# A change to a kernel

A Trainium2 kernel in raw Bass. Each change is traced through the code before it is run; then its result is given, and at the end why.

## The inputs

From the reference program:

~~~python
kernel_name = 'mk_decoder_preln_d2_seqx_r8_7bdd04'
~~~

The reference program's inputs, by name, type and shape:

~~~text
x: float32 [2, 512, 128]
ctx_1024: float32 [2, 154, 128]
L0_attn_w_qkv: float32 [3072, 128]
L0_attn_w_out: float32 [128, 1024]
L0_xattn_Wq: float32 [128, 128]
L0_xattn_bq: float32 [128]
L0_xattn_Wk: float32 [128, 128]
L0_xattn_bk: float32 [128]
L0_xattn_Wv: float32 [128, 128]
L0_xattn_bv: float32 [128]
L0_xattn_Wo: float32 [128, 128]
L0_xattn_bo: float32 [128]
L0_ffn_w_gate: float32 [352, 128]
L0_ffn_w_up: float32 [352, 128]
L0_ffn_w_down: float32 [128, 352]
L1_attn_Wq: float32 [6, 128, 128]
L1_attn_bq: float32 [6, 128]
L1_attn_Wk: float32 [6, 128, 128]
L1_attn_bk: float32 [6, 128]
L1_attn_Wv: float32 [6, 128, 128]
L1_attn_bv: float32 [6, 128]
L1_attn_Wo: float32 [6, 128, 128]
L1_attn_bo: float32 [6, 128]
L1_attn_omega: float32 [6, 8, 8]
L1_attn_g1: float32 [6, 128]
L1_attn_be1: float32 [6, 128]
L1_attn_W1: float32 [6, 128, 512]
L1_attn_bf1: float32 [6, 512]
L1_attn_W2: float32 [6, 512, 128]
L1_attn_bf2: float32 [6, 128]
L1_attn_g2: float32 [6, 128]
L1_attn_be2: float32 [6, 128]
L1_xattn_Wq: float32 [128, 128]
L1_xattn_bq: float32 [128]
L1_xattn_Wk: float32 [128, 128]
L1_xattn_bk: float32 [128]
L1_xattn_Wv: float32 [128, 128]
L1_xattn_bv: float32 [128]
L1_xattn_Wo: float32 [128, 128]
L1_xattn_bo: float32 [128]
L1_ffn_Wqkv: float32 [6, 128, 3072]
L1_ffn_q_scale: float32 [6, 64]
L1_ffn_k_scale: float32 [6, 64]
L1_ffn_Wo: float32 [6, 1024, 128]
L1_ffn_ln_g: float32 [6, 128]
L1_ffn_ln_b: float32 [6, 128]
L1_ffn_W1: float32 [6, 128, 682]
L1_ffn_b1: float32 [6, 682]
L1_ffn_W2: float32 [6, 341, 128]
L1_ffn_b2: float32 [6, 128]
~~~

## The kernel

This version passes the check below. Parts that the changes do not touch are left out, as marked.

~~~python
import math
from contextlib import ExitStack, contextmanager
import concourse.bass as bass
from concourse import mybir
F32 = mybir.dt.float32
BF16 = mybir.dt.bfloat16
ALU = mybir.AluOpType
ACT = mybir.ActivationFunctionType
AX = mybir.AxisListType.X
B, T, C = 2, 512, 128
N = B * T
NT = T // 128
S = 154
SH = S // 2
H, D = 16, 64
NP = H // 2
WIN = 32
INNER = H * D
# ... lines 19 to 21 left out
HS, DS = 16, 8
# ... lines 23 to 26 left out
NEG = -1e30
STAGE = 6
LAST = 'ABCDEF'[STAGE - 1]
class Signal:
    every = []
# ... lines 32 to 42 stand in the diff
        if loop is None:
            return n
        per = self.book["per"].get(loop, 0)
        if Loop.now == loop:
            return Loop.reg * per + n if per else n
        return n + (LAYERS - 1) * per
    def at(self, key):
        loop, n = self.book["key"].get(key, (None, 1))
        return self.sem, self.value(loop, n)
# ... lines 52 to 54 left out
def layers(eng, name, trips=LAYERS):
    before = {s: s.n for s in Signal.every}
    with eng.Fori(0, trips) as reg:
# ... lines 58 to 60 left out
        if s.n != n:
            s.book["per"][name] = s.n - n
            s.n = n + trips * (s.n - n)
# ... lines 64 to 69 stand in the diff
        def sg(name):
            return Signal(book, name, c.enter_context(nc.semaphore(name)))
        def raw(name):
            return c.enter_context(nc.semaphore(name))
        ps = c.enter_context(nc.psum_tensor("ps", [128, 8, 512], F32))
        x = sb("x", [128, N])
# ... lines 76 to 82 stand in the diff
        sq = sb("sq", [128, B, T])
        rs = sb("rs", [128, B, T])
        xn = sb("xn", [128, B, T])
        big = sb("big", [128, 38000])
# ... lines 87 to 100 left out
        full = [sg(f"full{k}") for k in range(8)]
        free = [sg(f"free{k}") for k in range(8)]
        taken = [Signal(book, f"taken{k}", None) for k in range(8)]
        dve_step, act_step, pool_step = sg("dve_step"), sg("act_step"), sg("pool_step")
        const_in, stored = raw("const_in"), raw("stored")
        centred, squared, rooted, normed = sg("centred"), sg("squared"), sg("rooted"), sg("normed")
        x_new = sg("x_new")
        S_ = {}
        def take(pe, *banks):
            for k in banks:
                t = taken[k]
                per = t.book["per"].get(Loop.now, 0) if Loop.now else 0
                v = (Loop.reg * per + t.n) if per else t.n
                if t.n > 0:
                    pe.wait_ge(free[k].sem, v)
                t.mark()
# ... lines 117 to 122 stand in the diff
            if center:
                take(pe, bank)
                pe.matmul(ps[:, bank, :], mean_m[:, :], src, start=True, stop=True).then_inc(*full[bank].mark((key, b, "mean")))
            pe.wait_ge(*squared.at((key, b)))
            take(pe, bank)
            pe.matmul(ps[:, bank, :], mean_m[:, :], sq[:, b, :], start=True, stop=True).then_inc(*full[bank].mark((key, b, "var")))
        def norm_dve(dve, key, b, bank, src, center=True, out_=None):
            if center:
                dve.wait_ge(*full[bank].at((key, b, "mean")))
                dve.tensor_tensor(xc[:, b, :], src, ps[:, bank, :], ALU.subtract).then_inc(*centred.mark((key, b)))
                dve.wait_ge(*centred.at((key, b)))
            dve.wait_ge(*rooted.at((key, b)))
            dve.tensor_tensor(xn[:, b, :] if out_ is None else out_, xc[:, b, :] if center else src, rs[:, b, :],
                              ALU.mult).then_inc(*normed.mark((key, b)))
        def norm_act(act, key, b, bank, src, eps, center=True, wait=()):
            if center:
                act.wait_ge(*centred.at((key, b)))
                act.sem_inc(free[bank].mark()[0], 1)
                act.activation(sq[:, b, :], xc[:, b, :], ACT.Square).then_inc(*squared.mark((key, b)))
            else:
                for w in wait:
                    act.wait_ge(*w)
                act.activation(sq[:, b, :], src, ACT.Square).then_inc(*squared.mark((key, b)))
            act.wait_ge(*full[bank].at((key, b, "var")))
            step(act, act_step, act.activation(rs[:, b, :], ps[:, bank, :], ACT.Ln, bias=eps5[:, eps:eps + 1]))
            act.sem_inc(free[bank].mark()[0], 1)
            act.activation(rs[:, b, :], rs[:, b, :], ACT.Exp, scale=-0.5).then_inc(*rooted.mark((key, b)))
        ar = Area()
        Wqkv = ar(5, INNER)
        Wo = ar(NP, C)
        QT = ar(NP, T)
        KT = ar(NP, T)
        V = ar(NT, INNER)
# ... lines 156 to 169 stand in the diff
        b1 = ar(6)
# ... lines 171 to 250 stand in the diff
                    last = pe.matmul(ps[:, 6, :], Wo[:, p, :], OT[:, p, :], start=p == 0, stop=p == NP - 1)
# ... lines 252 to 404 stand in the diff
            else:
                pe.wait_ge(*shifted.at(("F1", b)))
        cols = lambda b: slice(T * b, T * b + T)
        fix = sb("fix", [128, 3100])
        fat = [0]
        def keep(*dims):
# ... lines 411 to 413 left out
            assert fat[0] <= 3100, fat[0]
# ... lines 415 to 437 left out
        PE_ = a2(HS, S)
# ... lines 439 to 452 left out
        qb = a2(3, 88)
        eg = a2(2, I0)
        q_ready, k_ready, vv_ready = sg("q_ready"), sg("k_ready"), sg("vv_ready")
# ... lines 456 to 464 stand in the diff
            pe.matmul(ps[:, 0, :], w[:, 0, :], xn[:, b, :], start=True, stop=True).then_inc(*full[0].mark((key, b, "q")))
            take(pe, 1)
            pe.matmul(ps[:, 1, 0:S], w[:, 1, :], ctxT[:, b, :], start=True, stop=True).then_inc(*full[1].mark((key, b, "k")))
            take(pe, 2)
            for hf in range(2):
                last = pe.matmul(ps[0:SH, 2, 128 * hf:128 * hf + 128], ctxT[:, b, SH * hf:SH * hf + SH], w[:, 2, :],
                                 start=True, stop=True)
            last.then_inc(*full[2].mark((key, b, "v")))
        def qkv_act(act, key, b, bias):
            act.wait_ge(*full[0].at((key, b, "q")))
            act.activation(qt, ps[:, 0, :], ACT.Identity, bias=bias[:, 0:1]).then_inc(*q_ready.mark((key, b)))
            read(act, 0, q_ready, (key, b))
            act.wait_ge(*full[1].at((key, b, "k")))
            act.activation(kt, ps[:, 1, 0:S], ACT.Identity, bias=bias[:, 1:2]).then_inc(*k_ready.mark((key, b)))
            read(act, 1, k_ready, (key, b))
            act.wait_ge(*full[2].at((key, b, "v")))
            src = ps[0:SH, 2, 0:256].rearrange("p (a c) -> p a c", a=2)
            if key == "B":
                ins = act.activation(vt[0:SH, :, :], src, ACT.Copy)
            else:
                src = ps[0:SH, 2, 0:256].rearrange("p (a d) -> p a d", d=DS)
                ins = act.activation(vt1.rearrange("p a (h d) -> p (a h) d", d=9)[0:SH, :, 0:DS], src, ACT.Copy)
            ins.then_inc(*vv_ready.mark((key, b)))
            read(act, 2, vv_ready, (key, b))
        def out_pe(pe, key, b, w, src, wait):
            pe.wait_ge(*wait)
            take(pe, 3)
            pe.matmul(ps[:, 3, :], w, src, start=True, stop=True).then_inc(*full[3].mark((key, b, "y")))
        def out_dve(dve, key, b, bias, bank=3):
            dve.wait_ge(*full[bank].at((key, b, "y")))
            dve.scalar_tensor_tensor(x[:, cols(b)], ps[:, bank, :], bias, x[:, cols(b)], ALU.add, ALU.add)\
                .then_inc(*x_new.mark((key, b)))
            read(dve, bank, x_new, (key, b))
        def b_pe(pe):
            for b in range(B):
                norm_pe(pe, "B1", b, b, x[:, cols(b)], wait=(x_new.at(("A", b)),))
# ... lines 501 to 527 left out
        def b_act(act):
            for b in range(B):
                norm_act(act, "B1", b, b, None, 0)
            for b in range(B):
                qkv_act(act, "B", b, Bb)
                for t in range(NT + 1):
# ... lines 534 to 537 left out
                    if t > 0:
# ... lines 539 to 541 left out
                        act.activation(pt2[0:SH, u % 2, 0:256], ps[0:SH, k, 0:256], ACT.Copy).then_inc(*b_turn.mark((b, u)))
                        read(act, k, b_turn, (b, u))
                act.wait_ge(*full[2].at(("B", b, "o")))
                act.activation(ctxo, ps[:, 2, :], ACT.Identity, bias=Bb[:, 2:3]).then_inc(*b_ctx.mark(("B", b)))
                read(act, 2, b_ctx, ("B", b))
        def b_dve(dve):
            for b in range(B):
                norm_dve(dve, "B1", b, b, x[:, cols(b)])
            for b in range(B):
                for t in range(NT + 1):
                    if t < NT:
# ... lines 553 to 558 left out
                        for r in range(TOPK // 8):
                            src = sc_[:, i, :] if r == 0 else rem[:, i, :]
# ... lines 561 to 747 left out
        def e_act(act):
            for b in range(B):
                norm_act(act, "E1", b, b, None, 0)
            for b in range(B):
                qkv_act(act, "E", b, Eb)
                for t in range(NT):
                    for h in range(HS):
# ... lines 755 to 758 left out
                        ins = act.activation(PE_[:, h, :], ps[:, k, S * j:S * j + S], ACT.Exp, bias=mx[:, 1, h:h + 1], scale=DS ** -0.5)
# ... lines 760 to 833 left out
        def d_pe_layer(pe, L):
            pe.wait_ge(d_loaded, L * (16 * 7) + 16 * 7)
            pe.wait_ge(*d_om.at("om"))
            for b in range(B):
# ... lines 838 to 855 left out
                for ch in range(3):
                    take(pe, ch)
                    sl = slice(128 * ch, 128 * ch + 128)
# ... lines 859 to 869 left out
                for ch in range(NT):
                    sl = slice(128 * ch, 128 * ch + 128)
# ... lines 872 to 972 left out
        def d_dve_layer(dve, L):
# ... lines 974 to 977 left out
            for b in range(B):
                dve.wait_ge(*d_om.at("om"))
                dve.sem_inc(d_in.mark(b)[0], 1)
                for ch in range(3):
                    k = 3 + ch
                    dve.wait_ge(*full[k].at(("D", b, "st", ch)))
                    ins = dve.tensor_tensor(st[:, ch, :], ps[:, k, 0:144], own, ALU.mult)
                    if ch > 0:
                        step(dve, dve_step, ins)
                        ins = dve.tensor_tensor(st[:, ch, :], st[:, ch - 1, :], st[:, ch, :], ALU.add)
# ... lines 988 to 1029 left out
                dve.tensor_tensor(x[:, cols(b)], x[:, cols(b)], o[:, cols(b)], ALU.add).then_inc(*x_new.mark(("D", b)))
# ... lines 1031 to 1049 left out
        def f_pe_layer(pe, L):
# ... lines 1051 to 1055 left out
            for b in range(B):
                pe.wait_ge(*affine.at(("F", b)))
                for i, (c0, m) in enumerate(DIC):
                    for j in range(2):
                        k = 2 * i + j
                        take(pe, k)
                        pe.matmul(ps[0:m, k, :], W1[:, DI * j + c0:DI * j + c0 + m], xn[:, b, :], start=True, stop=True)\
                            .then_inc(*full[k].mark(("F", b, "f", k)))
# ... lines 1064 to 1067 left out
                last.then_inc(*full[6].mark(("F", b, "f2")))
        def f_pe(pe):
            for b in range(B):
                norm_pe(pe, "F0", b, b, x[:, cols(b)], wait=(x_new.at(("E", b)),))
# ... lines 1072 to 1074 left out
        def f_act_layer(act, L):
# ... lines 1076 to 1078 left out
            for b in range(B):
                act.wait_ge(*normed.at(("F1", b)))
                act.activation(xn[:, b, :], xn[:, b, :], ACT.Identity, bias=lng[:, 1:2], scale=lng[:, 0:1]).then_inc(*affine.mark(("F", b)))
            for b in range(B):
                for i, (c0, m) in enumerate(DIC):
                    k = 2 * i + 1
                    act.wait_ge(*full[k].at(("F", b, "f", k)))
                    if b == 1:
                        act.wait_ge(*f_mul.at((0, i)))
                    act.activation(fg[0:m, i, :], ps[0:m, k, :], ACT.Gelu, bias=b1[0:m, 3 + i:4 + i]).then_inc(*gg.mark((b, i)))
# ... lines 1089 to 1101 left out
        def f_dve_layer(dve, L):
            dve.wait_ge(fa_loaded, L * 48 + 48)
            for j in range(4):
                ins = dve.tensor_scalar(tab[:, j, :], tab0[:, j, :], scl[:, j:j + 1], None, ALU.mult)
# ... lines 1106 to 1109 left out
            for b in range(B):
                dve.wait_ge(*x_new.at(("F", b)))
# ... lines 1112 to 1116 left out
            for b in range(B):
                for i, (c0, m) in enumerate(DIC):
                    k = 2 * i
                    dve.wait_ge(*full[k].at(("F", b, "f", k)))
                    dve.wait_ge(*gg.at((b, i)))
                    if b == 1:
                        dve.wait_ge(*full[6].at(("F", 0, "f2")))
# ... lines 1124 to 1126 left out
                dve.wait_ge(*full[6].at(("F", b, "f2")))
                dve.scalar_tensor_tensor(x[:, cols(b)], ps[:, 6, :], lng[:, 2:3], x[:, cols(b)], ALU.add, ALU.add).then_inc(*x_new.mark(("Ff", b)))
                read(dve, 6, x_new, ("Ff", b))
            dve.sem_inc(f_used.mark("layer")[0], 1)
        def f_dve(dve):
            step(dve, dve_step, dve.memset(xsh[:, :, :], 0.0))
            step(dve, dve_step, dve.memset(P, 0.0))
            for b in range(B):
                norm_dve(dve, "F0", b, b, x[:, cols(b)])
                dve.tensor_copy(aside[:, b, :], x[:, cols(b)]).then_inc(*x_new.mark(("aside", b)))
                dve.wait_ge(*x_new.at(("aside", b)))
                dve.wait_ge(*normed.at(("F0", b)))
                dve.tensor_copy(x[:, cols(b)], xn[:, b, :]).then_inc(*x_new.mark(("F0", b)))
                dve.wait_ge(*x_new.at(("F0", b)))
            dve.wait_ge(f_const, 48)
            with layers(dve, "F") as L:
                f_dve_layer(dve, L)
            for b in range(B):
                dve.wait_ge(*x_new.at(("Ff", b)))
# ... lines 1146 to 1152 stand in the diff
        def ff_weights(sp, l):
            for dst, name in ((W1, "F_w1"), (W2.rearrange("p a b -> p (a b)"), "F_w2"), (b1, "F_b1"), (lng[:, 0:2], "F_ln"), (lng[:, 2:3], "F_b2")):
                sp.dma_start(dst, A[name][bass.ds(l * 128, 128), :]).then_inc(ff_loaded, 16)
        def f_sp(sp):
            sp.wait_ge(*x_new.at(("E", 1)))
            for dst, name in ((tab0, "tabF"), (seg, "seg"), (spread, "spread")):
                sp.dma_start(dst, A[name]).then_inc(f_const, 16)
            fa_weights(sp, 0)
            ff_weights(sp, 0)
            with layers(sp, "F", LAYERS - 1) as L:
                sp.wait_ge(*x_new.at(("F", 1)))
# ... lines 1164 to 1167 left out
        def load(eng, dst, src, sem):
            eng.dma_start(dst, src).then_inc(sem, 16)
        n_const = 18 * 16
        @block.sync
        def _(sp):
# ... lines 1173 to 1182 left out
            sp.wait_ge(*x_new.at((LAST if STAGE < 6 else "F_end", 1)))
# ... lines 1184 to 1186 left out
        def _(pe):
# ... lines 1188 to 1204 left out
        def _(act):
# ... lines 1206 to 1224 left out
        def _(dve):
# ... lines 1226 to 1231 left out
            attn_dve(dve, "A", False)
# ... lines 1233 to 1238 left out
            if STAGE >= 5:
                e_dve(dve)
            if STAGE >= 6:
# ... lines 1242 to 1248 stand in the diff
def swapped(w):
    w = w.reshape(*w.shape[:-1], H, 2, D // 2)
    return w[..., ::-1, :].reshape(*w.shape[:-3], INNER)
# ... lines 1252 to 1255 left out
def more(a, f, np):
# ... lines 1257 to 1263 left out
    for j, n in enumerate(("gate", "up")):
        for ch in range(3):
            part = f("L0_ffn_w_" + n)[128 * ch:128 * ch + 128]
# ... lines 1267 to 1289 left out
    a["F_wo"] = rows(g("Wo").reshape(L, NP, 128, C).transpose(0, 2, 1, 3).reshape(L, 128, NP * C))
    sw = lambda v: np.concatenate([v[:, D // 2:], v[:, :D // 2]], 1)
# ... lines 1292 to 1294 left out
    def parts(v):
        z = np.zeros((L, 3 * 128, v.shape[2]), np.float32)
        z[:, :DI] = v
        return z.reshape(L, 3, 128, -1).transpose(0, 2, 1, 3)
    a["F_w2"] = rows(parts(g("W2")).reshape(L, 128, 3 * C))
# ... lines 1300 to 1311 stand in the diff
    import concourse.bacc as bacc
    from concourse.bass_utils import run_bass_kernel_spmd as run
    f = lambda name: np.asarray(inp[name])
    a = {}
    a["x"] = f("x").reshape(N, C).T
    a["mean_m"] = np.full((128, 128), 1 / 128, np.float32)
    a["ident"] = np.eye(128, dtype=np.float32)
# ... lines 1319 to 1325 stand in the diff
    a["eps5"] = e
    half = np.arange(0, D, 2, dtype=np.float32)
    freqs = np.arange(T, dtype=np.float32)[:, None] * (1.0 / 10000.0 ** (half / D)).astype(np.float32)[None, :]
    cos, sin = np.cos(freqs).T, np.sin(freqs).T
    cos2 = np.concatenate([cos] * 4, 0)
    sin2 = np.concatenate([-sin, sin] * 2, 0)
    a["tab0"] = np.stack([cos2, sin2, cos2, sin2], 1).astype(np.float32)
    base = (half + 0.4 * D) / (1.4 * D)
    power = (np.arange(T, dtype=np.float32) - T // 2) / (WIN // 2)
    sc = (base[:, None] ** power[None, :]).astype(np.float32)
    sc = np.concatenate([sc] * 4, 0)
# ... lines 1337 to 1342 left out
    for turn in range(2):
        nc = bacc.Bacc("TRN2", target_bir_lowering=False, num_devices=1)
        A = {k: nc.dram_tensor(f"in_{k}", v.shape, mybir.dt.from_np(v.dtype), kind="ExternalInput").ap() for k, v in a.items()}
# ... lines 1346 to 1349 left out
~~~

## The check

Each version is built for the chip and then run in the instruction-level simulator with its race detector on. The run must end, and the outputs must be finite and agree with the reference within bounds. A version can fail by a data race, a semaphore race, a deadlock, NaN or inf, wrong values, a read of memory that it has not written, or a refusal by the build. The simulator fills memory that was never written with NaN and refuses most reads of bytes that still belong to an earlier tile.

## Change 1, to the kernel above

~~~diff
--- before.py
+++ after.py
@@ -32,11 +32,13 @@
     def __init__(self, book, name, sem):
         self.book = book.setdefault(name, {"key": {}, "per": {}})
         self.sem, self.name, self.n = sem, name, 0
-        self.loop = None
+        self.seen = set()
         Signal.every.append(self)
     def mark(self, key=None):
         self.n += 1
         if key is not None:
+            assert key not in self.seen, key
+            self.seen.add(key)
             self.book["key"][key] = (Loop.now, self.n)
         return self.sem, 1
     def value(self, loop, n):
@@ -64,6 +66,7 @@
     Loop.now = None
 def build(nc, A, out, book, stage=99):
     Signal.every = []
+    nc.disable_value_cache = True
     with ExitStack() as c:
         def sb(name, shape, dt=F32):
             return c.enter_context(nc.sbuf_tensor(name, shape, dt))
@@ -76,7 +79,7 @@
         mean_m = sb("mean_m", [128, 128])
         ident = sb("ident", [128, 128])
         identb = sb("identb", [128, 128], BF16)
-        band = sb("band", [128, 160], BF16)
+        band = sb("band", [128, 480], BF16)
         ones = sb("ones", [1, 128])
         eps5 = sb("eps5", [128, 4])
         xc = sb("xc", [128, B, T])
@@ -117,6 +120,9 @@
         def step(eng, sgn, ins, extra=None):
             ins.then_inc(*sgn.mark(("step", sgn.n)))
             eng.wait_ge(*sgn.at(("step", sgn.n - 1)))
+        def read(eng, bank, sgn, key):
+            eng.wait_ge(*sgn.at(key))
+            eng.sem_inc(free[bank].mark()[0], 1)
         def norm_pe(pe, key, b, bank, src, wait=(), center=True):
             for w in wait:
                 pe.wait_ge(*w)
@@ -156,14 +162,15 @@
         OT = ar(NP, T)
         tab0 = ar(4, T)
         tab = ar(4, T)
-        P = ar(2, 2, 256)
-        PT = ar(2, 2, 256)
+        P = ar(3, 4, 256)
+        PT = ar(2, 4, 128)
+        PTb = ar(2, 4, 32)
+        knr = ar(2, T)
         tmp = ar(4, T)
         sqh = ar(4, T)
-        rk = ar(T)
         rq = ar(NT, H)
-        seg = ar(NP, H)
-        spread = ar(NP, 128)
+        seg = ar(2)
+        spread = ar(128)
         scl = ar(4)
         W1 = ar(2 * DI)
         W2 = ar(3, C)
@@ -171,80 +178,84 @@
         fg = QT[:, 0:3, :]
         fh = QT[:, 3:6, :]
         lng = ar(3)
-        nm = sb("nm", [128, 2, 8])
+        nm = sb("nm", [128, 3, 16])
         QKV = ("q", "r", "k", "s")
         wsel = {"q": 0, "k": 1, "v": 2, "r": 3, "s": 4}
         roped, raised, v_ready, k_sq, q_sq = sg("roped"), sg("raised"), sg("v_ready"), sg("k_sq"), sg("q_sq")
         part1, part2 = sg("part1"), sg("part2")
         k_norm, q_norm, k_raised = sg("k_norm"), sg("q_norm"), sg("k_raised")
+        guarded, turned_b = sg("guarded"), sg("turned_b")
         topped, exped, scaled, turned, merged = sg("topped"), sg("exped"), sg("scaled"), sg("turned"), sg("merged")
         tabs_ready, gated, shifted = sg("tabs_ready"), sg("gated"), sg("shifted")
         attn_loaded, ffn_loaded = raw("attn_loaded"), raw("ffn_loaded")
+        UNITS = 2 * NP
+        def unit(u):
+            return u // 2, 2 * (u % 2), 2 * (u % 2)
         def attn_pe(pe, key, src, l2):
             for b in range(B):
                 src_ready(pe, key, b)
-                for p in range(NP):
-                    for j, w in enumerate(QKV):
-                        take(pe, j)
-                        pe.matmul(ps[:, j, :], Wqkv[:, wsel[w], 128 * p:128 * p + 128], src(b), start=True, stop=True)\
-                            .then_inc(*full[j].mark((key, b, p)))
+                for p in range(NP + 1):
+                    if p < NP:
+                        for j, w in enumerate(QKV):
+                            take(pe, j)
+                            pe.matmul(ps[:, j, :], Wqkv[:, wsel[w], 128 * p:128 * p + 128], src(b), start=True, stop=True)\
+                                .then_inc(*full[j].mark((key, b, p)))
+                        t, hf = p // 2, p % 2
+                        take(pe, 4)
+                        pe.matmul(ps[:, 4, :], src(b)[:, 128 * t:128 * t + 128], Wqkv[:, 2, 512 * hf:512 * hf + 512],
+                                  start=True, stop=True).then_inc(*full[4].mark((key, b, "v", p)))
                     if l2 and p > 0:
                         l2_pe(pe, key, b, p - 1)
-                if l2:
-                    l2_pe(pe, key, b, NP - 1)
-                for t in range(NT):
-                    for hf in range(2):
-                        take(pe, 4 + hf)
-                        pe.matmul(ps[:, 4 + hf, :], src(b)[:, 128 * t:128 * t + 128], Wqkv[:, 2, 512 * hf:512 * hf + 512],
-                                  start=True, stop=True).then_inc(*full[4 + hf].mark((key, b, "v", t)))
-                if l2:
-                    pe.wait_ge(*k_norm.at((key, b)))
-                    for p in range(NP):
-                        k = p % 4
-                        take(pe, k)
-                        pe.matmul(ps[:, k, :], spread[0:16, p, :], rk[0:16, :], start=True, stop=True)\
-                            .then_inc(*full[k].mark((key, b, "kn", p)))
-                units = [(p, t) for p in range(NP) for t in range(NT)]
-                for u in range(len(units) + 2):
-                    if u < len(units):
-                        p, t = units[u]
-                        sl = 2 * (u % 2)
-                        k0 = WIN if t == 0 else 0
-                        pe.wait_ge(*(k_raised if l2 else roped).at((key, b, p) if l2 else (key, b, p, "k")))
+                for u in range(UNITS + 3):
+                    if u < UNITS:
+                        p, t0, sl = unit(u)
                         pe.wait_ge(*roped.at((key, b, p, "q")))
+                        pe.wait_ge(*(k_raised.at((key, b, p)) if l2 else roped.at((key, b, p, "k"))))
                         take(pe, sl, sl + 1)
                         for h in range(2):
-                            pe.matmul(ps[:, sl + h, k0:160], identb[:, :], band[:, k0:160], start=True, stop=False)
-                            last = pe.matmul(ps[:, sl + h, k0:160], QT[64 * h:64 * h + 64, p, 128 * t:128 * t + 128],
-                                             KT[64 * h:64 * h + 64, p, 128 * t - WIN + k0:128 * t + 128],
-                                             start=False, stop=True)
-                            last.then_inc(*full[sl + h].mark((key, b, p, t)))
-                    if 1 <= u <= len(units):
-                        p, t = units[u - 1]
-                        pb, tb = (u - 1) % 2, 4 + (u - 1) % 2
-                        pe.wait_ge(*scaled.at((key, b, p, t)))
-                        take(pe, tb)
-                        for h in range(2):
+                            m0 = 0 if t0 == 0 else 160
+                            pe.matmul(ps[:, sl + h, 0:320], identb[:, :], band[:, m0:m0 + 320], start=True, stop=False)
+                        for i in range(2):
+                            t = t0 + i
+                            k0 = WIN if t == 0 else 0
+                            for h in range(2):
+                                last = pe.matmul(ps[:, sl + h, 160 * i + k0:160 * i + 160],
+                                                 QT[64 * h:64 * h + 64, p, 128 * t:128 * t + 128],
+                                                 KT[64 * h:64 * h + 64, p, 128 * t - WIN + k0:128 * t + 128],
+                                                 start=False, stop=i == 1)
+                                if i == 1:
+                                    last.then_inc(*full[sl + h].mark((key, b, "s", u)))
+                    if 0 <= u - 2 < UNITS:
+                        w = u - 2
+                        p, t0, _ = unit(w)
+                        tb = 4 + w % 2
+                        pe.wait_ge(*scaled.at((key, b, w)))
+                        take(pe, tb, 6)
+                        for j in range(4):
+                            last = pe.transpose(ps[:, tb, 128 * j:128 * j + 128], P[:, w % 3, j, 96 + WIN:256], ident[:, :])
+                        last.then_inc(*full[tb].mark((key, b, w)))
+                        for j in range(4):
+                            if t0 + j % 2 > 0:
+                                last = pe.transpose(ps[:, 6, 32 * j:32 * j + 32], P[0:32, w % 3, j, 0:128], ident[0:32, 0:32])
+                        last.then_inc(*full[6].mark((key, b, w)))
+                    if u >= 3:
+                        w = u - 3
+                        p, t0, _ = unit(w)
+                        pe.wait_ge(*turned.at((key, b, w)))
+                        pe.wait_ge(*turned_b.at((key, b, w)))
+                        if w == 0:
+                            pe.wait_ge(*v_ready.at((key, b, NP - 1)))
+                        if t0 == 0:
+                            take(pe, 7)
+                        for j in range(4):
+                            h, t = j // 2, t0 + j % 2
+                            f = 128 * p + 64 * h
+                            last = pe.matmul(ps[64 * h:64 * h + 64, 7, 128 * t:128 * t + 128], V[:, t, f:f + 64],
+                                             PT[:, w % 2, j, :], start=True, stop=t == 0)
                             if t > 0:
-                                pe.transpose(ps[:, tb, 256 * h:256 * h + 128], P[:, pb, h, 0:128], ident[:, :])
-                            last = pe.transpose(ps[:, tb, 256 * h + 128:256 * h + 256], P[:, pb, h, 128:256], ident[:, :])
-                        last.then_inc(*full[tb].mark((key, b, p, t)))
-                    if u >= 2:
-                        p, t = units[u - 2]
-                        pb, ob = u % 2, 6 + p % 2
-                        pe.wait_ge(*turned.at((key, b, p, t)))
-                        if t == 0:
-                            take(pe, ob)
-                            if p == 0:
-                                pe.wait_ge(*v_ready.at((key, b, NT - 1)))
-                        for h in range(2):
-                            o = ps[64 * h:64 * h + 64, ob, 128 * t:128 * t + 128]
-                            f = 128 * p + 64 * h
-                            last = pe.matmul(o, V[:, t, f:f + 64], PT[:, pb, h, 128:256], start=True, stop=t == 0)
-                            if t > 0:
-                                last = pe.matmul(o, V[96:128, t - 1, f:f + 64], PT[96:128, pb, h, 0:128],
-                                                 start=False, stop=True, tile_position=(96, 64 * h))
-                        last.then_inc(*full[ob].mark((key, b, p, t)))
+                                last = pe.matmul(ps[64 * h:64 * h + 64, 7, 128 * t:128 * t + 32], V[96:128, t - 1, f:f + 64],
+                                                 PTb[96:128, w % 2, j, :], start=False, stop=True, tile_position=(96, 64 * h))
+                        last.then_inc(*full[7].mark((key, b, w)))
                 take(pe, 6)
                 for p in range(NP):
                     pe.wait_ge(*merged.at((key, b, p)))
@@ -252,153 +263,148 @@
                 last.then_inc(*full[6].mark((key, b, "y")))
         def l2_pe(pe, key, b, p):
             pe.wait_ge(*k_sq.at((key, b, p)))
+            take(pe, 5)
+            pe.matmul(ps[:, 5, :], spread[:, :], sqh[:, 2 + p % 2, :], start=True, stop=True).then_inc(*full[5].mark((key, b, "ssk", p)))
+            pe.wait_ge(*q_sq.at((key, b, p)))
             if p == 0:
-                take(pe, 6, 7)
-            m = pe.matmul(ps[0:16, 6, :], seg[:, p, :], sqh[:, 2 + p % 2, :], start=p == 0, stop=p == NP - 1)
-            pe.wait_ge(*q_sq.at((key, b, p)))
+                take(pe, 7)
             for t in range(NT):
                 last = pe.matmul(ps[:, 7, 16 * t + 2 * p:16 * t + 2 * p + 2], sqh[:, p % 2, 128 * t:128 * t + 128],
-                                 seg[:, 0, 0:2], start=True, stop=True)
+                                 seg[:, 0:2], start=True, stop=True)
             last.then_inc(*full[7].mark((key, b, "ssq", p)))
-            if p == NP - 1:
-                pass
         def attn_act(act, key, l2):
             for b in range(B):
-                for p in range(NP):
-                    if l2:
-                        if p >= 2:
-                            act.wait_ge(*full[7].at((key, b, "ssq", p - 2)))
-                        act.wait_ge(*full[0].at((key, b, p)))
-                        act.activation(sqh[:, p % 2, :], ps[:, 0, :], ACT.Square).then_inc(*q_sq.mark((key, b, p)))
-                        act.wait_ge(*full[2].at((key, b, p)))
-                        act.activation(sqh[:, 2 + p % 2, :], ps[:, 2, :], ACT.Square).then_inc(*k_sq.mark((key, b, p)))
-                for t in range(NT):
-                    for hf in range(2):
-                        act.wait_ge(*full[4 + hf].at((key, b, "v", t)))
-                        act.activation(V[:, t, 512 * hf:512 * hf + 512], ps[:, 4 + hf, :], ACT.Copy)\
-                            .then_inc(*(free[4].mark() if hf == 0 else v_ready.mark((key, b, t))))
-                    act.wait_ge(*v_ready.at((key, b, t)))
-                    act.sem_inc(free[5].mark()[0], 1)
+                for p in range(NP + 1):
+                    if p < NP:
+                        if l2:
+                            if p >= 2:
+                                act.wait_ge(*full[7].at((key, b, "ssq", p - 2)))
+                            act.wait_ge(*full[0].at((key, b, p)))
+                            act.activation(sqh[:, p % 2, :], ps[:, 0, :], ACT.Square).then_inc(*q_sq.mark((key, b, p)))
+                            act.wait_ge(*full[2].at((key, b, p)))
+                            act.activation(sqh[:, 2 + p % 2, :], ps[:, 2, :], ACT.Square).then_inc(*k_sq.mark((key, b, p)))
+                        t, hf = p // 2, p % 2
+                        act.wait_ge(*full[4].at((key, b, "v", p)))
+                        act.activation(V[:, t, 512 * hf:512 * hf + 512], ps[:, 4, :], ACT.Copy).then_inc(*v_ready.mark((key, b, p)))
+                        read(act, 4, v_ready, (key, b, p))
+                    if l2 and p > 0:
+                        w = p - 1
+                        kn = knr[:, w % 2, :]
+                        act.wait_ge(*guarded.at((key, b, w)))
+                        step(act, act_step, act.activation(kn, kn, ACT.Ln, scale=2.0 ** 20))
+                        act.activation(kn, kn, ACT.Exp, scale=-0.5, bias=eps5[:, 3:4]).then_inc(*k_norm.mark((key, b, w)))
                 if l2:
-                    act.wait_ge(*part1.at((key, b, "guard")))
-                    step(act, act_step, act.activation(rk[0:16, :], rk[0:16, :], ACT.Ln, scale=2.0 ** 20))
-                    act.activation(rk[0:16, :], rk[0:16, :], ACT.Exp, scale=-0.5, bias=eps5[0:16, 3:4])\
-                        .then_inc(*k_norm.mark((key, b)))
+                    act.wait_ge(*guarded.at((key, b, "q")))
                     step(act, act_step, act.activation(rq, rq, ACT.Ln, scale=2.0 ** 20))
                     act.activation(rq, rq, ACT.Exp, scale=-0.5, bias=eps5[:, 3:4]).then_inc(*q_norm.mark((key, b)))
-                units = [(p, t) for p in range(NP) for t in range(NT)]
-                for u in range(len(units) + 1):
-                    if u < len(units):
-                        p, t = units[u]
-                        sl, pb = 2 * (u % 2), u % 2
-                        k0 = WIN if t == 0 else 0
-                        act.wait_ge(*topped.at((key, b, p, t)))
-                        for h in range(2):
-                            sc = rq8[:, t, 2 * p + h:2 * p + h + 1] if l2 else D ** -0.5
-                            ins = act.activation(P[:, pb, h, 96 + k0:256], ps[:, sl + h, k0:160], ACT.Exp,
-                                                 bias=nm[:, u % 2, 2 + h:3 + h], scale=sc,
-                                                 accum_out=nm[:, u % 2, 4 + h:5 + h])
-                            if h == 0:
+                for u in range(UNITS + 2):
+                    if u < UNITS:
+                        p, t0, sl = unit(u)
+                        act.wait_ge(*topped.at((key, b, u)))
+                        for j in range(4):
+                            h, i = j // 2, j % 2
+                            sc = rq8[:, t0 + i, 2 * p + h:2 * p + h + 1] if l2 else D ** -0.5
+                            ins = act.activation(P[:, u % 3, j, 96:256], ps[:, sl + h, 160 * i:160 * i + 160], ACT.Exp,
+                                                 bias=nm[:, u % 3, 4 + j:5 + j], scale=sc, accum_out=nm[:, u % 3, 8 + j:9 + j])
+                            if j == 1:
                                 ins.then_inc(*free[sl].mark())
-                            else:
-                                ins.then_inc(*exped.mark((key, b, p, t)))
-                        act.wait_ge(*exped.at((key, b, p, t)))
-                        act.sem_inc(free[sl + 1].mark()[0], 1)
-                    if u >= 1:
-                        p, t = units[u - 1]
-                        tb, pb = 4 + (u - 1) % 2, (u - 1) % 2
-                        act.wait_ge(*full[tb].at((key, b, p, t)))
-                        src_ = ps[:, tb, :].rearrange("p (h k) -> p h k", h=2)
-                        if t == 0:
-                            ins = act.activation(PT[:, pb, :, 128:256], src_[:, :, 128:256], ACT.Copy)
-                        else:
-                            step(act, act_step, act.activation(PT[96:128, pb, :, 0:128], src_[96:128, :, 0:128], ACT.Copy))
-                            ins = act.activation(PT[:, pb, :, 128:256], src_[:, :, 128:256], ACT.Copy)
-                        ins.then_inc(*turned.mark((key, b, p, t)))
-                        act.wait_ge(*turned.at((key, b, p, t)))
-                        act.sem_inc(free[tb].mark()[0], 1)
+                        ins.then_inc(*exped.mark((key, b, u)))
+                        read(act, sl + 1, exped, (key, b, u))
+                    if u >= 2:
+                        w = u - 2
+                        tb = 4 + w % 2
+                        act.wait_ge(*full[tb].at((key, b, w)))
+                        act.activation(PT[:, w % 2, :, :], ps[:, tb, :].rearrange("p (j k) -> p j k", j=4), ACT.Copy)\
+                            .then_inc(*turned.mark((key, b, w)))
+                        read(act, tb, turned, (key, b, w))
         rq8 = sb("rq8", [128, NT, H])
         def attn_dve(dve, key, l2):
             for b in range(B):
-                for p in range(NP):
-                    for j, w in enumerate(QKV):
-                        if l2 and w == "q":
-                            dve.wait_ge(*q_sq.at((key, b, p)))
-                        elif l2 and w == "k":
-                            dve.wait_ge(*k_sq.at((key, b, p)))
-                        else:
-                            dve.wait_ge(*full[j].at((key, b, p)))
-                        if (b, p) != (0, 0):
-                            pp = (b, p - 1) if p else (b - 1, NP - 1)
-                            dve.wait_ge(*roped.at((key, *pp, "q" if j < 2 else "k")))
-                        dve.tensor_tensor(tmp[:, j, :], ps[:, j, :], (tab if l2 else tab0)[:, j, :], ALU.mult)\
-                            .then_inc(*(part1 if j < 2 else part2).mark((key, b, p, j)))
-                        dve.wait_ge(*(part1 if j < 2 else part2).at((key, b, p, j)))
-                        dve.sem_inc(free[j].mark()[0], 1)
+                for p in range(NP + 1):
+                    if p < NP:
+                        for j, w in enumerate(QKV):
+                            if l2 and w == "q":
+                                dve.wait_ge(*q_sq.at((key, b, p)))
+                            elif l2 and w == "k":
+                                dve.wait_ge(*k_sq.at((key, b, p)))
+                            else:
+                                dve.wait_ge(*full[j].at((key, b, p)))
+                            if (b, p) != (0, 0):
+                                pp = (b, p - 1) if p else (b - 1, NP - 1)
+                                dve.wait_ge(*roped.at((key, *pp, "q" if j < 2 else "k")))
+                            part = part1 if j < 2 else part2
+                            dve.tensor_tensor(tmp[:, j, :], ps[:, j, :], (tab if l2 else tab0)[:, j, :], ALU.mult)\
+                                .then_inc(*part.mark((key, b, p, j)))
+                            read(dve, j, part, (key, b, p, j))
+                    if l2 and p > 0:
+                        w = p - 1
+                        dve.wait_ge(*full[5].at((key, b, "ssk", w)))
+                        if w >= 2:
+                            dve.wait_ge(*k_raised.at((key, b, w - 2)))
+                        elif b > 0:
+                            dve.wait_ge(*k_raised.at((key, b - 1, NP - 2 + w)))
+                        dve.tensor_scalar(knr[:, w % 2, :], ps[:, 5, :], 1e-24, None, ALU.max).then_inc(*guarded.mark((key, b, w)))
+                        read(dve, 5, guarded, (key, b, w))
                 if l2:
                     dve.wait_ge(*full[7].at((key, b, "ssq", NP - 1)))
-                    step(dve, dve_step, dve.tensor_scalar(rk[0:16, :], ps[0:16, 6, :], 1e-24, None, ALU.max))
-                    dve.sem_inc(free[6].mark()[0], 1)
                     dve.tensor_scalar(rq, ps[:, 7, 0:64].rearrange("p (t h) -> p t h", t=NT), 1e-24, None, ALU.max)\
-                        .then_inc(*part1.mark((key, b, "guard")))
-                    dve.wait_ge(*part1.at((key, b, "guard")))
-                    dve.sem_inc(free[7].mark()[0], 1)
-                    for p in range(NP):
-                        k = p % 4
-                        dve.wait_ge(*full[k].at((key, b, "kn", p)))
-                        dve.wait_ge(*roped.at((key, b, p, "k")))
-                        dve.tensor_tensor(KT[:, p, :], KT[:, p, :], ps[:, k, :], ALU.mult)\
-                            .then_inc(*k_raised.mark((key, b, p)))
-                        dve.wait_ge(*k_raised.at((key, b, p)))
-                        dve.sem_inc(free[k].mark()[0], 1)
+                        .then_inc(*guarded.mark((key, b, "q")))
+                    read(dve, 7, guarded, (key, b, "q"))
                     dve.wait_ge(*q_norm.at((key, b)))
                     step(dve, dve_step, dve.tensor_scalar(rq8[:, :, :], rq, 8.0, None, ALU.mult))
-                units = [(p, t) for p in range(NP) for t in range(NT)]
-                for u in range(len(units) + 1):
-                    if u < len(units):
-                        p, t = units[u]
-                        sl, i = 2 * (u % 2), u % 2
-                        k0 = WIN if t == 0 else 0
-                        dve.wait_ge(*full[sl].at((key, b, p, t)))
-                        dve.wait_ge(*full[sl + 1].at((key, b, p, t)))
-                        if u >= 2:
-                            dve.wait_ge(*exped.at((key, b, *units[u - 2])))
-                        step(dve, dve_step, dve.tensor_reduce(nm[:, i, 0:2], ps[:, sl:sl + 2, k0:160], AX, ALU.max))
+                for u in range(UNITS + 4):
+                    if u < UNITS:
+                        p, t0, sl = unit(u)
+                        i = u % 3
+                        dve.wait_ge(*full[sl].at((key, b, "s", u)))
+                        dve.wait_ge(*full[sl + 1].at((key, b, "s", u)))
+                        step(dve, dve_step, dve.tensor_reduce(nm[:, i, 0:4], ps[:, sl:sl + 2, 0:320].rearrange("p h (i k) -> p h i k", i=2),
+                                                              AX, ALU.max))
                         if l2:
-                            step(dve, dve_step, dve.tensor_tensor(nm[:, i, 0:2], nm[:, i, 0:2], rq8[:, t, 2 * p:2 * p + 2], ALU.mult))
-                        dve.tensor_scalar(nm[:, i, 2:4], nm[:, i, 0:2], -1.0 if l2 else -D ** -0.5, None, ALU.mult)\
-                            .then_inc(*topped.mark((key, b, p, t)))
-                    if u >= 1:
-                        p, t = units[u - 1]
-                        i = (u - 1) % 2
-                        k0 = WIN if t == 0 else 0
-                        dve.wait_ge(*exped.at((key, b, p, t)))
-                        step(dve, dve_step, dve.reciprocal(nm[:, i, 6:8], nm[:, i, 4:6]))
-                        for h in range(2):
-                            ins = dve.tensor_scalar(P[:, i, h, 96 + k0:256], P[:, i, h, 96 + k0:256],
-                                                    nm[:, i, 6 + h:7 + h], None, ALU.mult)
-                        ins.then_inc(*scaled.mark((key, b, p, t)))
-                        if t == 1 and p > 0:
-                            merge_dve(dve, key, b, p - 1)
-                merge_dve(dve, key, b, NP - 1)
+                            step(dve, dve_step, dve.tensor_tensor(
+                                nm[:, i, 0:4].rearrange("p (h i) -> p h i", h=2), nm[:, i, 0:4].rearrange("p (h i) -> p h i", h=2),
+                                rq8[:, t0:t0 + 2, 2 * p:2 * p + 2].rearrange("p i h -> p h i"), ALU.mult))
+                        dve.tensor_scalar(nm[:, i, 4:8], nm[:, i, 0:4], -1.0 if l2 else -D ** -0.5, None, ALU.mult)\
+                            .then_inc(*topped.mark((key, b, u)))
+                    if 1 <= u <= UNITS:
+                        w = u - 1
+                        i = w % 3
+                        dve.wait_ge(*exped.at((key, b, w)))
+                        step(dve, dve_step, dve.reciprocal(nm[:, i, 12:16], nm[:, i, 8:12]))
+                        dve.tensor_tensor(P[:, i, :, 96:256], P[:, i, :, 96:256],
+                                          nm[:, i, 12:16].unsqueeze(2).to_broadcast([128, 4, 160]), ALU.mult)\
+                            .then_inc(*scaled.mark((key, b, w)))
+                    if 2 <= u < UNITS + 2:
+                        w = u - 2
+                        j0 = 1 if w % 2 == 0 else 0
+                        v = lambda a: a.rearrange("p (h i k) -> p h i k", h=2, i=2)[96:128, :, j0:2, :]
+                        dve.wait_ge(*full[6].at((key, b, w)))
+                        dve.tensor_copy(v(PTb[:, w % 2, :, :].rearrange("p j k -> p (j k)")), v(ps[:, 6, 0:128]))\
+                            .then_inc(*turned_b.mark((key, b, w)))
+                        read(dve, 6, turned_b, (key, b, w))
+                    if u >= 4 and (u - 4) % 2 == 1:
+                        merge_dve(dve, key, b, (u - 4) // 2)
                 dve.wait_ge(*full[6].at((key, b, "y")))
                 dve.tensor_tensor(x[:, T * b:T * b + T], x[:, T * b:T * b + T], ps[:, 6, :], ALU.add)\
                     .then_inc(*x_new.mark((key, b)))
-                dve.wait_ge(*x_new.at((key, b)))
-                dve.sem_inc(free[6].mark()[0], 1)
+                read(dve, 6, x_new, (key, b))
         def merge_dve(dve, key, b, p):
-            ob = 6 + p % 2
-            dve.wait_ge(*full[ob].at((key, b, p, NT - 1)))
-            dve.tensor_copy(OT[:, p, :], ps[:, ob, :]).then_inc(*merged.mark((key, b, p)))
-            dve.wait_ge(*merged.at((key, b, p)))
-            dve.sem_inc(free[ob].mark()[0], 1)
-        def attn_pool(pool, key):
-            for b in range(B):
-                for p in range(NP):
-                    pool.wait_ge(*part1.at((key, b, p, 1)))
-                    pool.tensor_tensor(QT[:, p, :], tmp[:, 0, :], tmp[:, 1, :], ALU.add).then_inc(*roped.mark((key, b, p, "q")))
-                    pool.wait_ge(*part2.at((key, b, p, 3)))
-                    pool.tensor_tensor(KT[:, p, :], tmp[:, 2, :], tmp[:, 3, :], ALU.add).then_inc(*roped.mark((key, b, p, "k")))
+            dve.wait_ge(*full[7].at((key, b, 2 * p + 1)))
+            dve.tensor_copy(OT[:, p, :], ps[:, 7, :]).then_inc(*merged.mark((key, b, p)))
+            read(dve, 7, merged, (key, b, p))
+        def attn_pool(pool, key, l2):
+            for b in range(B):
+                for p in range(NP + 1):
+                    if p < NP:
+                        pool.wait_ge(*part1.at((key, b, p, 1)))
+                        pool.tensor_tensor(QT[:, p, :], tmp[:, 0, :], tmp[:, 1, :], ALU.add).then_inc(*roped.mark((key, b, p, "q")))
+                        pool.wait_ge(*part2.at((key, b, p, 3)))
+                        pool.tensor_tensor(KT[:, p, :], tmp[:, 2, :], tmp[:, 3, :], ALU.add).then_inc(*roped.mark((key, b, p, "k")))
+                    if l2 and p > 0:
+                        w = p - 1
+                        pool.wait_ge(*roped.at((key, b, w, "k")))
+                        pool.wait_ge(*k_norm.at((key, b, w)))
+                        pool.tensor_tensor(KT[:, w, :], KT[:, w, :], knr[:, w % 2, :], ALU.mult).then_inc(*k_raised.mark((key, b, w)))
         def src_ready(pe, key, b):
             if key == "A":
                 pe.wait_ge(*normed.at(("A2", b)))
@@ -456,9 +462,6 @@
         picked, b_exp, b_prob, b_turn, b_ctx = sg("picked"), sg("b_exp"), sg("b_prob"), sg("b_turn"), sg("b_ctx")
         signed, q4, turned4, expg, hgate = sg("signed"), sg("q4"), sg("turned4"), sg("expg"), sg("hgate")
         kb_ready, e_max, e_exp, e_turn_a, e_turn_d, e_norm = sg("kb_ready"), sg("e_max"), sg("e_exp"), sg("e_turn_a"), sg("e_turn_d"), sg("e_norm")
-        def read(eng, bank, sgn, key):
-            eng.wait_ge(*sgn.at(key))
-            eng.sem_inc(free[bank].mark()[0], 1)
         def qkv_pe(pe, key, b, w):
             pe.wait_ge(*normed.at((key + "1", b)))
             take(pe, 0)
@@ -1146,7 +1149,7 @@
                 dve.tensor_tensor(x[:, cols(b)], x[:, cols(b)], aside[:, b, :], ALU.add).then_inc(*x_new.mark(("F_end", b)))
         def f_pool(pool):
             with layers(pool, "F") as L:
-                attn_pool(pool, "F")
+                attn_pool(pool, "F", True)
         def fa_weights(sp, l):
             for dst, name in ((Wqkv.rearrange("p a b -> p (a b)"), "F_w"), (scl, "F_scl"), (Wo.rearrange("p a b -> p (a b)"), "F_wo")):
                 sp.dma_start(dst, A[name][bass.ds(l * 128, 128), :]).then_inc(fa_loaded, 16)
@@ -1242,7 +1245,7 @@
                 f_dve(dve)
         @block.gpsimd
         def _(pool):
-            attn_pool(pool, "A")
+            attn_pool(pool, "A", False)
             if STAGE >= 6:
                 f_pool(pool)
         print([(taken[k].n, free[k].n) for k in range(8)])
@@ -1300,12 +1303,8 @@
     a["F_b1"] = rows(np.concatenate([parts(g("b1")[:, :DI, None])[..., 0], parts(g("b1")[:, DI:, None])[..., 0]], 2))
     a["F_ln"] = rows(np.stack([g("ln_g"), g("ln_b")], 2))
     a["F_b2"] = rows(g("b2")[:, :, None])
-    seg = np.zeros((128, NP, H), np.float32)
-    spread = np.zeros((128, NP, 128), np.float32)
-    for p in range(NP):
-        for j in range(2):
-            seg[64 * j:64 * j + 64, p, 2 * p + j] = 1
-            spread[2 * p + j, p, 64 * j:64 * j + 64] = 1
+    seg = (i[:, None] // D == np.arange(2)[None, :]).astype(np.float32)
+    spread = (i[:, None] // D == i[None, :] // D).astype(np.float32)
     a["seg"], a["spread"] = seg, spread
 def kernel(**inp):
     import numpy as np
@@ -1319,7 +1318,9 @@
     import ml_dtypes
     a["identb"] = np.eye(128).astype(ml_dtypes.bfloat16)
     q, k = np.arange(128)[:, None], np.arange(160)[None, :]
-    a["band"] = np.where((k >= q) & (k <= q + WIN), 0.0, NEG).astype(ml_dtypes.bfloat16)
+    see = (k >= q) & (k <= q + WIN)
+    see = np.concatenate([see & (k >= WIN), see, see], 1)
+    a["band"] = np.where(see, 0.0, NEG).astype(ml_dtypes.bfloat16)
     a["ones"] = np.ones((1, 128), np.float32)
     e = np.zeros((128, 4), np.float32)
     e[:] = [1e-5, 1e-6, math.log(0.25), 10 * math.log(2)]
~~~

### Trace

1. Diff, in order.
   - `Signal`: a `seen` set, and an assert on repeated keys.
   - `nc.disable_value_cache`.
   - `band` grows from 160 to 480 columns.
   - `read` moves up.
   - Area: `P` becomes [3,4,256], `PT` [2,4,128]; `PTb` and `knr` are new, `rk` is gone; `seg` is [128,2], `spread` [128,128].
   - `nm` is [3,16]; `guarded` and `turned_b` are new.
   - PE, act, dve and pool attention: 16 units of two query tiles and two heads, a third `P` slot, V projections on bank 4, `ssk` on bank 5, previous-key transposes on bank 6, PV on bank 7.
   - Host: `seg`, `spread`, `band`.

2. Key assert. Could a bank's `full` repeat a key? In the attention code, banks 0 to 3 carry (key,b,p) and (key,b,"s",u). Bank 4 carries (key,b,"v",p) and (key,b,w). Bank 5 carries "ssk" and odd w. Bank 6 carries w, "y" and "f2". Bank 7 carries "ssq" and w. All differ. `step` keys use the rising `sgn.n`. A loop body is traced once, and `Signal` objects are made afresh per build. Marks in omitted lines cannot be checked.

3. Area space, in floats:
   - Wqkv 5120, Wo 1024, four buffers of 4096 = 16384: 22528.
   - tab0, tab, tmp and sqh at 2048 each: 30720.
   - P 3072, PT 1024, PTb 256, knr 1024, rq 64, seg 2, spread 128, scl 4: 36294.
   - W1 at most 768 if the three chunks are at most 128 wide, W2 384, b1 6, lng 3: 37455.

   That is below 38000 by 545 floats, 2180 bytes. Other SBUF growth is 640 bytes of band and 128 of nm, which is small.

4. Masks. For t0 = 0, `band[:, 0:320]` is the first-tile mask then the ordinary mask; for t0 = 2, `160:480` is the ordinary one twice. The mask matmul has `start=True` and writes columns 0:320, so act's read of tile 0's columns 0:32 finds NEG and exp gives 0. The score matmuls accumulate on written bits. The i = 0 score has `stop=False`; by the Trainium skill's PSUM page the last flag behaves like 0, so the values are right.

5. Slot `P[u % 3]`: may exp u = 3 overwrite while the bank 6 transpose of w = 0 still reads columns 96:128? `full[tb]` is incremented before those transposes, so it alone does not cover them. DVE iteration 2 waits `full[6]` for w = 0 before it issues `topped` 3, and act waits `topped` 3. A middle trip, u = 9, has w = 6 waited in DVE iteration 8. For b = 1, u = 0 reuses the slot of w = 15, whose `full[6]` DVE awaited at iteration 17. Closed by that wait.

6. `nm` slots. DVE at u writes 0:8 of slot u%3. The reader exp u-3 was awaited through `exped` in DVE iteration u-2. Columns 12:16 of w were last read by the scaling of w-3, which `scaled`, PE and `full[6]` return to DVE. The removed `exped` wait is thus replaced.

7. PT and PTb, two slots. At PE iteration 4 the transposes are w = 2, and PV w = 0 was issued at iteration 3. The Trainium skill says matmuls complete in program order, so `full` for w = 2 implies PV 0 has finished reading. Does PV read an unwritten PTb part? Even w copies i = 1 only, j = 1 and 3, and PV uses just those where t > 0; odd w copies all four. Only queries 0 to 31 see previous keys (k < 32, k >= q), so 32 columns suffice.

8. P columns 0:96 in the bank 6 transposes: `dve.memset(P, 0.0)` covers them in F. For A the lines before `attn_dve(dve, "A", False)` are left out; the old transposes read the same columns.

9. Bank 7. `take` at even w only; odd w writes columns 256:512 with `start=True`, which clears bits but not data. The 32-column addition directly follows its own start, so its bits are set. merge runs at u = 5, 7, ..., 19 for p = 0 to 7, waiting full[7] of w = 2p+1, then frees.

10. Deadlock, unit phase. PE at 5: scores 5, transposes 3 (scaled 3 from DVE 4, free[6] of w = 2 from DVE 4), then take(7) for PV 2 needs merge 0. DVE at 5 needs scores 5, `exped` 4 and full[6] of 3, all before PE's take. Act reaches exp 4 after turning w = 1. At the end, PE's u = 18 does PV 15, DVE's u = 19 merges p = 7, and the output matmul waits `merged`. No cycle.

11. Projection phase with l2. PE at p = 1: projections 1, V 1, then ssk 0 on bank 5. DVE at 1 ropes p = 1, then guards w = 0; act at 1 frees bank 4 before waiting `guarded` 0; pool ropes 1 then raises 0. DVE at p = 3 (w = 2) waits `k_raised` 0, from pool trip 1. b = 1 with w = 0 and 1 waits raises 6 and 7 of b = 0. Bank 7 is freed after "ssq" 7 by `guarded` "q". `sqh` reuse at p waits ssq p-2, issued after ssk p-2. No cycle.

12. Bank frees. Act frees `sl` on j = 1 after j = 0; the queue is strict FIFO. DVE's reduce of both banks is complete before `topped`, so act and DVE do not meet in a bank. Bank 0 in l2 still waits `q_sq` before DVE's read.

13. Operand shapes. `tensor_reduce(nm[:, i, 0:4], ...)` has a flat output of 4 against a [2,2] reduction: element counts agree, but whether the builder wants equal ranks is not settled; the Trainium skill does not say. The DVE copy starts at partition 96 with 32 partitions; only one input is in PSUM. Pool's KT multiply is SBUF only.

14. Host. `spread` as a 128 by 128 matrix with a 64 by 64 block of ones for each head gives each head's sum on its 64 partitions; knr is its inverse root, the same norm as before. `i` in `more` is defined in lines left out. One wait of f_const 48 covers seg and spread; the PE side's wait is left out.

15. Forecast: no ordering or value fault stands. The riskiest access is exp into the reused P slot, closed by DVE's `dve.wait_ge(*full[6].at((key, b, w)))` ahead of `topped`. What remains is a build refusal over the reduce shape, a hidden repeated key, or register pressure with the value cache off.

Verdict before the run: it passes the check (chance of passing: 71 in 100).

### Result

The version passed the check.

## Why change 1 passed

A near version deadlocked:

~~~text
DeadlockException: Deadlock detected!
simulate(): machine quiescent with 54 timeline(s) still parked — deadlock:
  core 0 I-10600: parked on SemWait { wait: SyncWait { sync_type: semaphore, id: 100, ant_name: Some("full0"), wait_mode: sem_ge_imm, wait_value: Some(12), wait_reg: None }, receive_overhead_ns: 7 }
  core 0 I-16634: parked on SemWait { wait: SyncWait { sync_type: semaphore, id: 131, ant_name: Some("part1"), wait_mode: sem_ge_imm, wait_value: Some(2), wait_reg: None }, receive_overhead_ns: 35 }
[cut]
~~~

From that version to this one (the hunks that bear on the fault; 2 others are left out):

~~~diff
--- before.py
+++ after.py
@@ -33,9 +33,11 @@
         self.book = book.setdefault(name, {"key": {}, "per": {}})
         self.sem, self.name, self.n = sem, name, 0
-        self.loop = None
+        self.seen = set()
         Signal.every.append(self)
     def mark(self, key=None):
         self.n += 1
         if key is not None:
+            assert key not in self.seen, key
+            self.seen.add(key)
             self.book["key"][key] = (Loop.now, self.n)
         return self.sem, 1
@@ -223,5 +225,5 @@
                                                  start=False, stop=i == 1)
                                 if i == 1:
-                                    last.then_inc(*full[sl + h].mark((key, b, u)))
+                                    last.then_inc(*full[sl + h].mark((key, b, "s", u)))
                     if 0 <= u - 2 < UNITS:
                         w = u - 2
@@ -251,12 +253,7 @@
                             last = pe.matmul(ps[64 * h:64 * h + 64, 7, 128 * t:128 * t + 128], V[:, t, f:f + 64],
                                              PT[:, w % 2, j, :], start=True, stop=t == 0)
-                        pe.wait_ge(*turned_b.at((key, b, w)))
-                        for j in range(4):
-                            h, t = j // 2, t0 + j % 2
-                            f = 128 * p + 64 * h
                             if t > 0:
                                 last = pe.matmul(ps[64 * h:64 * h + 64, 7, 128 * t:128 * t + 32], V[96:128, t - 1, f:f + 64],
-                                                 PTb[96:128, w % 2, j, :], start=False, stop=True, tile_position=(96, 64 * h),
-                                                 skip_group_check=True)
+                                                 PTb[96:128, w % 2, j, :], start=False, stop=True, tile_position=(96, 64 * h))
                         last.then_inc(*full[7].mark((key, b, w)))
                 take(pe, 6)
@@ -360,6 +357,6 @@
                         p, t0, sl = unit(u)
                         i = u % 3
-                        dve.wait_ge(*full[sl].at((key, b, u)))
-                        dve.wait_ge(*full[sl + 1].at((key, b, u)))
+                        dve.wait_ge(*full[sl].at((key, b, "s", u)))
+                        dve.wait_ge(*full[sl + 1].at((key, b, "s", u)))
                         step(dve, dve_step, dve.tensor_reduce(nm[:, i, 0:4], ps[:, sl:sl + 2, 0:320].rearrange("p h (i k) -> p h i k", i=2),
                                                               AX, ALU.max))
~~~

`Signal.mark` keeps one count per key, and a later mark with the same key replaces the earlier one. Bank 0 counts projections under `(key, b, p)` and even score units under `(key, b, "s", u)`; the `"s"` keeps them apart.

The near version marked scores with `(key, b, u)`, so unit 0 replaced projection 0 in `full0`. DVE's wait for the first projection then asked for the first score's count. Eight projections, that first one included, precede this score on bank 0, so 12 fits three earlier marks on that bank, likely the norms, plus eight, plus one; the norm lines are partly left out.

The cycle follows from the code. DVE is likely parked at `full0` 12 before its first multiply. Pool's first wait, `part1` 2, needs the marks for j = 0 and j = 1, which that DVE queue never makes. PE cannot issue the second projection on bank 0, because `take` waits for DVE's free, and scores also need `roped` from pool. The rule comes from the code, and the two parked waits fit it.

The added `assert key not in self.seen, key` would stop such a key at build (not run). The near version also started all four PV tiles before the additions. By the Trainium skill's PSUM page a later start clears the bank's bits, so partial sums could be overwritten; not run, and absent here.

On a chip. No chip run of this version is shown, and a pass in the simulator leaves that open.

The trace in hindsight. The forecast was right. Step 2 decided it: it listed `(key,b,p)` beside `(key,b,"s",u)` on banks 0 to 3 and found the keys distinct, which is what the near version lacked. Step 9's "directly follows its own start" also closes the PV order that differs there. Step 15 named the reuse of `P` as riskiest; that line holds, but the near run broke at the key instead.



The result settles for this run the doubts of step 13 on the flat reduce output and of step 15 on a hidden repeated key and registers. Steps 2, 8 and 14 rested partly on left-out lines; step 13 left the builder's rule open.

To carry over. When a change renumbers work that shares a counted semaphore with another phase, list every key marked on that semaphore: if two marks share a key in a last-one-wins table, a wait for the earlier event asks for the later count.
